# A change to a kernel

A Trainium2 kernel in raw Bass. Each change is traced through the code before it is run; then its result is given, and at the end why.

## The inputs

The reference program's inputs, by name, type and shape:

~~~text
x: float32 [32, 256, 256]
ctx_1024: float32 [32, 256, 256]
itok_Bx1xSx1_0_63: int32 [32, 1, 256, 1]
L0_attn_Wq: float32 [256, 1024]
L0_attn_Wk: float32 [256, 256]
L0_attn_Wv: float32 [256, 256]
L0_attn_Wo: float32 [1024, 256]
L0_xattn_ln_q_w: float32 [256]
L0_xattn_ln_q_b: float32 [256]
L0_xattn_w_q: float32 [256, 256]
L0_xattn_b_q: float32 [256]
L0_xattn_ln_k_w: float32 [256]
L0_xattn_ln_k_b: float32 [256]
L0_xattn_w_k: float32 [256, 256]
L0_xattn_b_k: float32 [256]
L0_xattn_ln_v_w: float32 [256]
L0_xattn_ln_v_b: float32 [256]
L0_xattn_w_v: float32 [256, 256]
L0_xattn_b_v: float32 [256]
L0_xattn_ln_o_w: float32 [256]
L0_xattn_ln_o_b: float32 [256]
L0_xattn_w_o: float32 [256, 256]
L0_xattn_b_o: float32 [256]
L0_ffn_w_gate: float32 [1024, 256]
L0_ffn_w_up: float32 [1024, 256]
L0_ffn_w_down: float32 [256, 1024]
~~~

## The kernel

This version passes the check below. Parts that the changes do not touch are left out, as marked.

~~~python
from contextlib import ExitStack
import numpy as np
import concourse.bass as bass
from concourse import mybir
ALU = mybir.AluOpType
ACT = mybir.ActivationFunctionType
F32 = mybir.dt.float32
BF16 = mybir.dt.bfloat16
F32R = mybir.dt.float32r
I32 = mybir.dt.int32
AX_X = mybir.AxisListType.X
P = 128
B, L, D = 32, 256, 256
TT = L // P
KT = D // P
H, KV, HD = 16, 4, 64
PAIRS = H // 2
# ... lines 18 to 20 left out
K1 = L - WIN
INNER = 1024
IC = INNER // P
MAGIC = 12582912.0
# ... lines 25 to 34 stand in the diff
    x2_ready=2, out_ready=2,
    C_mm=1, NX_mm=1, KV_mm=2, QX_mm=1, KXT_mm=1, QXT_mm=1, SX0_mm=4, SX1_mm=8, TX0_mm=4, TX1_mm=8,
    OX_mm=4, BX_mm=2, NO_mm=1, PO_mm=1,
    cellq_ready=1, pen_ready=2, mask_ready=2, cT_ready=1, nT_ready=1, kx_raw=2, vx_ready=2, qx_raw=1,
# ... lines 39 to 41 left out
    XQ_mm=1, G_mm=4, U_mm=4, HT_mm=2, D_mm=1, quant_x=6, xq_shift=2, xq_ready=1, xs_tanh=1, xs_half=1,
    xqT_ready=1, tanh_ready=4, gate_ready=4, h_ready=4, quant_h=10, hq_shift=2, hq_ready=2, hqT_ready=2, y3_ready=2,
)
# ... lines 45 to 68 stand in the diff
FEED = ("quant_x", "XQ", "quant_h", "G", "U", "HT", "D", "y3_stats", "y3_apply")
def of_self(step):
    return step[0] in SELF
def of_head(step):
    return step[0] in ("X", "kT", "V") or (step[0] == "proj" and step[2] < 2) or (step[0] == "qT" and step[1] < 2)
def of_keys(step):
    return step[0] in KEYS or (step[0] == "KX" and step[1] < 2)
def of_feed(step):
    return step[0] in FEED
STEPS = dict(
# ... lines 79 to 83 left out
    last=[x for x in BODY if not of_self(x) and not of_keys(x)],
    final=[x for x in BODY if of_feed(x)],
)
def at(name, batch, k=0):
    return (batch + CREDIT) * COUNT[name] + (k + 1)
def landed(name, batch):
    return (batch + CREDIT + 1) * COUNT[name]
def build(nc, a, out):
    with ExitStack() as ctx:
        def sb(name, shape, dt=F32):
            return ctx.enter_context(nc.sbuf_tensor(name, shape, dt))
        sem = {name: ctx.enter_context(nc.semaphore(name)) for name in COUNT}
# ... lines 96 to 101 left out
        psum = [ctx.enter_context(nc.psum_tensor(f"bank{i}", [P, 512], F32)) for i in range(8)]
        QKV = (2 * KV + H) * HD
        w_hi = sb("w_hi", [P, KT, QKV], F32R)
# ... lines 105 to 111 stand in the diff
        ropex = sb("ropex", [P, 2, 2, TT, XD])
        pen0 = sb("pen0", [P, P])
        pen1 = sb("pen1", [P, K1])
# ... lines 115 to 119 left out
        ident = sb("ident", [P, P])
# ... lines 121 to 126 left out
        x_hi = sb("x_hi", [P, KT, L], F32R)
        x_lo = sb("x_lo", [P, KT, L], F32R)
        xtok = sb("xtok", [P, TT, D])
        ctxt = sb("ctxt", [P, TT, D])
        cellk = sb("cellk", [P, L], I32)
        cellq = sb("cellq", [P, TT], I32)
        cellqf = sb("cellqf", [P, TT])
# ... lines 134 to 143 stand in the diff
        precs = sb("precs", [P, 2 * H])
        pT = sb("pT", [P, 2, 2, TT, L])
        oT = sb("oT", [P, PAIRS, L])
        bn = sb("bn", [P, 6, TT, 6])
# ... lines 148 to 183 left out
        xq = hq[:, 0:TT * D].rearrange("p (t n) -> p t n", t=TT)
        hqT = sb("hqT", [P, TT, IC, P], BF16)
        y3 = sb("y3", [P, TT, D])
        kx_tok, qx_tok = nx, y2
        turn = [pTx[:].rearrange("p s h c n -> p (s h c n)")[:, n * 4 * D:(n + 1) * 4 * D].rearrange("p (c t n) -> p c t n", c=2, t=TT)
                for n in range(2)]
        stage = [prob[:].rearrange("p s c n -> p (s c n)"), oT[:].rearrange("p h n -> p (h n)"),
                 pTx[:, 0:2, :, :, :].rearrange("p t h c n -> p (t h c n)")[:, 0:2048]]
        raw_w = [hh[:].rearrange("p t n -> p (t n)")[:, 0:QKV], pT[:].rearrange("p s c k n -> p (s c k n)")[:, 0:QKV]]
        ones = qx[:, 0, 0:P]
        bwide = px0[:].rearrange("p c h n -> p (c h n)").rearrange("p (c k n) -> p c k n", c=4, k=KT)
        LN = [y, x1, o_tok, y2]
        first_loads = [
            (raw_w[0], a["wqkv"][0:P, :]), (raw_w[1], a["wqkv"][P:2 * P, :]),
# ... lines 198 to 204 stand in the diff
            (wo[:], a["wo"].rearrange("(k p) n -> p k n", p=P)),
            (wqx[:], a["wqx"].rearrange("(k p) n -> p k n", p=P)),
            (wkvx[:], a["wkvx"].rearrange("(k p) n -> p k n", p=P)),
# ... lines 208 to 211 left out
        ] + [(brow[:, n, :], a["b_" + c].rearrange("(a n) -> a n", a=1).to_broadcast([P, D])) for n, c in enumerate("qkvo")]
# ... lines 213 to 223 left out
        def _(sp):
# ... lines 225 to 236 left out
                sp.wait_ge(sem["x_hi"], at("x_hi", b - 1))
                sp.wait_ge(sem["x_lo"], at("x_lo", b - 1))
                sp.dma_start(xT[:], xT_dram[:, :, bass.ds(b * L, L)]).then_inc(sem["xT_loaded"], 16)
            def load_xtok(b):
                sp.wait_ge(sem["y_ready"], at("y_ready", b - 1))
# ... lines 242 to 248 left out
            for dst, src in flat_loads:
                sp.dma_start(dst, src).then_inc(weights_loaded, 16)
# ... lines 251 to 272 left out
        def _(pe):
            mm = nc.tensor.matmul
            def transposes(bank, blocks):
# ... lines 276 to 285 stand in the diff
                return last
            def run(phase, bm, br):
                head = phase in ("second", "third", "body")
                bh = 0 if phase == "first" else bm + 1 if head else None
# ... lines 290 to 292 left out
                for step in STEPS[phase]:
                    kind, args = step[0], step[1:]
                    if kind == "proj":
                        t, c = args
                        b = bm if c == 2 else bh
                        if c < 2 and t == 0:
                            pe.wait_ge(sem["x_hi"], at("x_hi", b))
                            pe.wait_ge(sem["x_lo"], at("x_lo", b))
                        if (t, c) == (0, 0):
                            pe.wait_ge(sem["rot_prod"], at("rot_prod", b - 1, 17))
                        else:
                            pe.wait_ge(sem["rot_prod"], at("rot_prod", b, 3 * (2 * c + t) - 1))
                        if (t, c) in ((1, 0), (0, 1)):
                            pe.wait_ge(sem["v_new"], at("v_new", b, 2 * c + t - 1))
                        parts = ((x_hi, w_hi), (x_lo, w_hi), (x_hi, w_lo))
                        for i in range(KT * 3):
                            k, (xs, ws) = i // 3, parts[i % 3]
                            last = mm(psum[BANKS["proj"]][:], xs[:, k, t * P:(t + 1) * P], ws[:, k, c * 512:(c + 1) * 512],
# ... lines 311 to 361 stand in the diff
                        n = 2 * p + q
                        pe.wait_ge(sem["p_norm"], at("p_norm", bm, n))
                        pe.wait_ge(sem["pT_ready"], at("pT_ready", bm, n - 1))
                        transposes(psum[BANKS["T"]], [prob[:, n % 4, c, k * P:(k + 1) * P] for c in range(2) for k in range(TT)])\
                            .then_inc(sem["T_mm"], 1)
                    elif kind == "O":
                        p, = args
# ... lines 369 to 385 stand in the diff
                        pe.wait_ge(sem["oT_ready"], at("oT_ready", br, PAIRS - 1))
                        if phase != "last":
                            pe.wait_ge(sem["q_ready"], at("q_ready", bm, 1))
                        for t in range(TT):
                            for k in range(PAIRS):
                                last = mm(psum[BANKS["W"]][:, t * D:(t + 1) * D], oT[:, k, t * P:(t + 1) * P], wo[:, k, :],
                                          start=k == 0, stop=k == PAIRS - 1)
                        last.then_inc(sem["W_mm"], 1)
# ... lines 394 to 409 left out
                    elif kind == "KV":
# ... lines 411 to 417 left out
                        for k in range(KT):
                            last = mm(psum[7][:], cT[:, k, t * P:(t + 1) * P], wkvx[:, k, :], start=k == 0, stop=k == KT - 1)
                        last.then_inc(sem["KV_mm"], 1)
                    elif kind == "QX":
                        pe.wait_ge(sem["nT_ready"], at("nT_ready", br))
                        for t in range(TT):
                            for k in range(KT):
                                last = mm(psum[7][:, t * D:(t + 1) * D], nT[:, k, t * P:(t + 1) * P], wqx[:, k, :],
# ... lines 426 to 474 left out
                    elif kind == "OX":
# ... lines 476 to 482 left out
                        for blk, kt, first, last_ in ((0, 0, True, True), (1, 0, True, False), (2, 1, False, True)):
                            col = P if blk else 0
                            for h in range(4):
                                last = mm(psum[7][32 * h:32 * h + 32, col:col + P], vx[:, kt, 4 * t + h, :],
# ... lines 487 to 495 left out
                    elif kind == "PO":
                        pe.wait_ge(sem["noT_ready"], at("noT_ready", br))
                        for t in range(TT):
                            for k in range(KT):
                                last = mm(psum[7][:, t * D:(t + 1) * D], noT[:, k, t * P:(t + 1) * P], wox[:, k, :],
# ... lines 501 to 508 left out
                    elif kind == "G":
# ... lines 510 to 515 left out
                        for k in range(KT):
                            last = mm(psum[BANKS["G"]][:], xqT[:, k, t * P:(t + 1) * P], wg16[:, k, c * 512:(c + 1) * 512],
                                      start=k == 0, stop=k == KT - 1)
                        last.then_inc(sem["G_mm"], 1)
                    elif kind == "U":
# ... lines 521 to 525 left out
                        for k in range(KT):
                            last = mm(psum[BANKS["U"]][:], xqT[:, k, t * P:(t + 1) * P], wu16[:, k, c * 512:(c + 1) * 512],
# ... lines 528 to 539 left out
                    elif kind == "D":
                        pe.wait_ge(sem["hqT_ready"], at("hqT_ready", bf, 1))
                        for t in range(TT):
                            for k in range(IC):
                                last = mm(psum[7][:, t * D:(t + 1) * D], hqT[:, t, k, :], wd16[:, k, :],
# ... lines 545 to 564 left out
        def _(dve):
# ... lines 566 to 585 left out
            def quant_h(b, t):
                dve.wait_ge(sem["h_ready"], at("h_ready", b, 2 * t + 1))
                v.tensor_reduce(hs[:, 0, t:t + 1], hh[:, t, :], AX_X, ALU.max, apply_absolute_value=True).then_inc(sem["quant_h"], 1)
                dve.wait_ge(sem["quant_h"], at("quant_h", b, 5 * t))
                v.tensor_scalar(hs[:, 1, t:t + 1], hs[:, 0, t:t + 1], ax[:, 6, t:t + 1], EPS, ALU.mult, ALU.max).then_inc(sem["quant_h"], 1)
                dve.wait_ge(sem["quant_h"], at("quant_h", b, 5 * t + 1))
                v.reciprocal(hs[:, 2, t:t + 1], hs[:, 1, t:t + 1]).then_inc(sem["quant_h"], 1)
                dve.wait_ge(sem["quant_h"], at("quant_h", b, 5 * t + 2))
                v.tensor_scalar(hs[:, 3, t:t + 1], hs[:, 2, t:t + 1], 127.0, ax[:, 6, t:t + 1], ALU.mult, ALU.mult).then_inc(sem["quant_h"], 1)
                dve.wait_ge(sem["quant_h"], at("quant_h", b, 5 * t + 3))
                v.tensor_scalar(hh[:, t, :], hh[:, t, :], hs[:, 3, t:t + 1], MAGIC, ALU.mult, ALU.add).then_inc(sem["hq_shift"], 1)
                v.tensor_scalar(hs[:, 5, t:t + 1], hs[:, 1, t:t + 1], 1.0 / 127.0, wk1[:, 2:3], ALU.mult, ALU.mult).then_inc(sem["quant_h"], 1)
                dve.wait_ge(sem["hq_shift"], at("hq_shift", b, t))
                dve.wait_ge(sem["HT_mm"], at("HT_mm", b, t - 1))
                v.tensor_scalar(hq[:], hh[:, t, :], MAGIC, 127.0, ALU.subtract, ALU.min).then_inc(sem["hq_ready"], 1)
            def run(phase, bm, br):
                head = phase in ("second", "third", "body")
                bh = 0 if phase == "first" else bm + 1 if head else None
# ... lines 604 to 606 left out
                for step in STEPS[phase]:
                    kind, args = step[0], step[1:]
                    if kind == "X":
                        dve.wait_ge(sem["x_hi"], at("x_hi", bh))
                        v.tensor_tensor(x_lo[:], xT[:], x_hi[:].bitcast(F32), ALU.subtract).then_inc(sem["x_lo"], 1)
                    elif kind == "proj":
                        t, c = args
                        b = bm if c == 2 else bh
                        n = 2 * c + t
                        heads = 8 if c else KV
                        bank = psum[BANKS["proj"]][:, 0:heads * HD].rearrange("p (h a n) -> p h a n", h=heads, a=2)
                        cosine = rope[:, 0, t:t + 1, :].to_broadcast([P, heads, HD])
                        sine = rope[:, 1, t:t + 1, :].to_broadcast([P, heads, HD])
# ... lines 620 to 626 stand in the diff
                        for a_ in range(2):
                            lo = a_ * HD // 2
                            v.tensor_tensor(by_sin[:, :, lo:lo + HD // 2], bank[:, :, 1 - a_, :], sine[:, :, lo:lo + HD // 2],
                                            ALU.mult).then_inc(sem["rot_prod"], 1)
                        if c == 0:
# ... lines 632 to 646 stand in the diff
                        dve.wait_ge(sem["p_exp"], at("p_exp", bm, 2 * n + 1))
                        v.reciprocal(precs[:, 2 * n:2 * n + 2], psums[:, 2 * n:2 * n + 2]).then_inc(sem["p_recip"], 1)
                    elif kind == "W":
                        dve.wait_ge(sem["xtok_loaded"], landed("xtok_loaded", br))
                        dve.wait_ge(sem["W_mm"], at("W_mm", br))
                        v.tensor_tensor(y[:], psum[BANKS["W"]][:].rearrange("p (t n) -> p t n", t=TT), xtok[:], ALU.add)\
                            .then_inc(sem["y_ready"], 1)
                    elif kind == "y_stats":
                        dve.wait_ge(sem["y_ready"], at("y_ready", br))
                        ln_stats(LN_Y, br)
                    elif kind == "ctx_stats":
                        dve.wait_ge(sem["ctx_loaded"], landed("ctx_loaded", bk))
                        for t in range(TT):
                            v.bn_stats(bn[:, LN_CTX, t, :], ctxt[:, t, :]).then_inc(sem["ctx_stats"], 1)
                        for t in range(TT):
                            dve.wait_ge(sem["ctx_stats"], at("ctx_stats", bk, t))
# ... lines 663 to 668 left out
                    elif kind == "ctx_apply":
                        dve.wait_ge(sem["ctx_rstd"], at("ctx_rstd", bk))
                        for t in range(TT):
                            v.tensor_scalar(ncx[:, t, :], ctxt[:, t, :], mv[:, LN_CTX, t, 0:1], rstd[:, LN_CTX, t:t + 1],
                                            ALU.subtract, ALU.mult).then_inc(sem["nc_ready"], 1)
# ... lines 674 to 703 left out
                    elif kind == "SX0":
# ... lines 705 to 709 left out
                        for h in range(4):
                            v.tensor_tensor_reduce(out=px0[:, t % 2, h, :], in0=psum[BANKS["SX"]][:, h * P:(h + 1) * P],
                                                   in1=mask0[:], scale=-1.0, scalar=3.0e38, op0=ALU.add, op1=ALU.min,
                                                   accum_out=nmx[:, 0, 4 * t + h:4 * t + h + 1]).then_inc(sem["sx0_neg"], 1)
                    elif kind == "SX1":
# ... lines 715 to 718 left out
                        for c in range(2):
                            h = 4 * t + 2 * hf + c
                            v.tensor_tensor_reduce(out=px1[:, n % 3, c, WIN:L], in0=psum[BANKS["SX"]][:, c * K1:(c + 1) * K1],
                                                   in1=mask1[:], scale=-1.0, scalar=3.0e38, op0=ALU.add, op1=ALU.min,
                                                   accum_out=nmx[:, 1, h:h + 1]).then_inc(sem["sx1_neg"], 1)
# ... lines 724 to 759 left out
                        v.tensor_reduce(amx[:], x2[:], AX_X, ALU.max, apply_absolute_value=True).then_inc(sem["quant_x"], 1)
                        dve.wait_ge(sem["quant_x"], at("quant_x", bf, 0))
                        v.tensor_scalar(ax[:, 0, :], amx[:], EPS, None, ALU.max).then_inc(sem["quant_x"], 1)
                        dve.wait_ge(sem["quant_x"], at("quant_x", bf, 1))
                        v.reciprocal(ax[:, 1, :], ax[:, 0, :]).then_inc(sem["quant_x"], 1)
                        dve.wait_ge(sem["quant_x"], at("quant_x", bf, 2))
                        v.tensor_scalar(ax[:, 2, :], ax[:, 1, :], 127.0, None, ALU.mult).then_inc(sem["quant_x"], 1)
                        dve.wait_ge(sem["quant_x"], at("quant_x", bf, 3))
# ... lines 768 to 770 left out
                        v.tensor_scalar(ax[:, 3, :], ax[:, 0, :], 1.0 / 127.0, None, ALU.mult).then_inc(sem["quant_x"], 1)
# ... lines 772 to 775 left out
                        dve.wait_ge(sem["quant_x"], at("quant_x", bf, 4))
                        v.tensor_scalar(ax[:, 4, :], ax[:, 3, :], wk1[:, 0:1], None, ALU.mult).then_inc(sem["xs_tanh"], 1)
                        v.tensor_tensor(ax[:, 5, :], ax[:, 3, :], ax[:, 3, :], ALU.mult).then_inc(sem["quant_x"], 1)
                        dve.wait_ge(sem["quant_x"], at("quant_x", bf, 5))
# ... lines 780 to 790 left out
                        v.scalar_tensor_tensor(out=part, in0=part, scalar=1.0, in1=psum[BANKS["G"]][:], op0=ALU.add, op1=ALU.mult)\
# ... lines 792 to 794 left out
                        v.tensor_tensor(part, part, psum[BANKS["U"]][:], ALU.mult).then_inc(sem["h_ready"], 1)
# ... lines 796 to 813 left out
                            v.bn_stats(bn[:, LN_Y3, t, :], y3[:, t, :]).then_inc(sem["y3_stats"], 1)
                        for t in range(TT):
                            dve.wait_ge(sem["y3_stats"], at("y3_stats", bf, t))
# ... lines 817 to 851 left out
            for n in range(3):
                dve.wait_ge(pre_dve, 27 + n)
                v.tensor_scalar(stage[n], stage[n], MAGIC, 1.0, ALU.subtract, ALU.min).then_inc(pre_dve, 1)
            for n, dst in enumerate((wg16, wu16, wd16)):
                dve.wait_ge(pre_dve, 30 + n)
                v.tensor_scalar(dst[:].rearrange("p k n -> p (k n)"), stage[n], -1.0, None, ALU.max).then_inc(pre_dve, 1)
# ... lines 858 to 867 left out
        def _(act):
            def run(phase, bm, br):
                head = phase in ("second", "third", "body")
                bh = 0 if phase == "first" else bm + 1 if head else None
# ... lines 872 to 874 left out
                for step in STEPS[phase]:
                    kind, args = step[0], step[1:]
                    if kind == "X":
# ... lines 878 to 916 stand in the diff
                        nc.scalar.copy(pT[:, p % 2, :, :, q * P:(q + 1) * P].rearrange("p c k n -> p (c k) n"),
                                       psum[BANKS["T"]][:].rearrange("p (c n) -> p c n", c=4)).then_inc(sem["pT_ready"], 1)
                    elif kind == "O":
                        u, = args
                        act.wait_ge(sem["O_mm"], at("O_mm", bm, u))
                        nc.scalar.copy(oT[:, u, :], psum[BANKS["O"]][:, 0:L]).then_inc(sem["oT_ready"], 1)
                    elif kind == "C":
                        act.wait_ge(sem["C_mm"], at("C_mm", bk))
                        act.wait_ge(sem["KV_mm"], at("KV_mm", bk - 1, 1))
                        nc.scalar.copy(cT[:], psum[7][:].rearrange("p (k n) -> p k n", k=KT)).then_inc(sem["cT_ready"], 1)
                    elif kind == "NX":
                        act.wait_ge(sem["NX_mm"], at("NX_mm", br))
                        act.wait_ge(sem["PO_mm"], at("PO_mm", br - 1))
                        nc.scalar.copy(nT[:], psum[7][:].rearrange("p (k n) -> p k n", k=KT)).then_inc(sem["nT_ready"], 1)
                    elif kind == "NO":
                        act.wait_ge(sem["NO_mm"], at("NO_mm", br))
                        act.wait_ge(sem["QX_mm"], at("QX_mm", br))
                        nc.scalar.copy(noT[:], psum[7][:].rearrange("p (k n) -> p k n", k=KT)).then_inc(sem["noT_ready"], 1)
                    elif kind == "KXT":
                        act.wait_ge(sem["KXT_mm"], at("KXT_mm", bk))
                        act.wait_ge(sem["kx_ready"], at("kx_ready", bk - 1, 3))
                        nc.scalar.copy(kxT[:], psum[7][:].rearrange("p (k n) -> p k n", k=KT)).then_inc(sem["kxT_ready"], 1)
                    elif kind == "QXT":
                        act.wait_ge(sem["QXT_mm"], at("QXT_mm", br))
                        act.wait_ge(sem["SX1_mm"], at("SX1_mm", br - 1, 7))
                        nc.scalar.copy(qx[:], psum[7][:].rearrange("p (k n) -> p k n", k=KT)).then_inc(sem["qxT_ready"], 1)
                    elif kind == "SX0":
# ... lines 944 to 946 left out
                        for h in range(4):
                            i = 4 * t + h
                            act.wait_ge(sem["sx0_neg"], at("sx0_neg", br, i))
                            nc.scalar.activation(px0[:, t % 2, h, :], px0[:, t % 2, h, :], ACT.Exp, bias=nmx[:, 0, i:i + 1],
                                                 scale=-1.0, accum_out=sumx[:, 0, i:i + 1]).then_inc(sem["px0_exp"], 1)
                    elif kind == "SX1":
                        t, hf = args
                        n = 2 * t + hf
                        for c in range(2):
                            i = 2 * n + c
                            act.wait_ge(sem["sx1_neg"], at("sx1_neg", br, i))
                            nc.scalar.activation(px1[:, n % 3, c, WIN:L], px1[:, n % 3, c, WIN:L], ACT.Exp,
                                                 bias=nmx[:, 1, i:i + 1], scale=-1.0, accum_out=sumx[:, 1, i:i + 1])\
# ... lines 960 to 988 left out
        def _(pool):
            g = nc.gpsimd
            def ln_rstd(b, n):
                pool.wait_ge(sem["ln_mv"], at("ln_mv", b, 2 * n + 1))
                pool.sem_inc(waits_passed, 1)
                g.tensor_scalar(veps[:, n, :], mv[:, n, :, 1], EPS, None, ALU.add).then_inc(sem["ln_eps"], 1)
# ... lines 995 to 1001 left out
            def run(phase, bm, br):
                head = phase in ("second", "third", "body")
                bh = 0 if phase == "first" else bm + 1 if head else None
# ... lines 1005 to 1007 left out
                for step in STEPS[phase]:
                    kind, args = step[0], step[1:]
                    if kind == "proj":
                        t, c = args
# ... lines 1012 to 1027 stand in the diff
                        pool.sem_inc(waits_passed, 1)
                        g.tensor_copy(v_sb[:], v_new[:]).then_inc(sem["v_ready"], 1)
                    elif kind == "R":
                        p, q = args
                        n = 2 * p + q
                        pool.wait_ge(sem["p_recip"], at("p_recip", bm, n))
                        g.tensor_tensor(prob[:, n % 4, :, :], prob[:, n % 4, :, :],
                                        precs[:, 2 * n:2 * n + 2].unsqueeze(2).to_broadcast([P, 2, L]), ALU.mult)\
                            .then_inc(sem["p_norm"], 1)
                    elif kind == "y_stats":
                        ln_rstd(br, LN_Y)
                    elif kind == "ctx_stats":
                        pool.wait_ge(sem["ctx_mv"], at("ctx_mv", bk, 1))
                        pool.sem_inc(waits_passed, 1)
                        g.tensor_scalar(veps[:, LN_CTX, :], mv[:, LN_CTX, :, 1], EPS, None, ALU.add).then_inc(sem["ctx_eps"], 1)
                        pool.wait_ge(sem["ctx_eps"], at("ctx_eps", bk))
                        g.tensor_tensor(rstd[:, LN_CTX, :], veps[:, LN_CTX, :], minus_half[:], ALU.pow).then_inc(sem["ctx_rstd"], 1)
                    elif kind == "y_apply":
# ... lines 1046 to 1050 left out
                    elif kind == "y3_stats":
                        pool.wait_ge(sem["y3_mv"], at("y3_mv", bf, 1))
                        pool.sem_inc(waits_passed, 1)
                        g.tensor_scalar(veps[:, LN_Y3, :], mv[:, LN_Y3, :, 1], EPS, None, ALU.add).then_inc(sem["y3_eps"], 1)
                        pool.wait_ge(sem["y3_eps"], at("y3_eps", bf))
                        g.tensor_tensor(rstd[:, LN_Y3, :], veps[:, LN_Y3, :], minus_half[:], ALU.pow).then_inc(sem["y3_rstd"], 1)
                    elif kind == "x1_apply":
                        pool.wait_ge(sem["nx_ready"], at("nx_ready", br, 1))
                        g.tensor_tensor(x1[:], x1[:], brow[:, 3:4, :].to_broadcast([P, TT, D]), ALU.add).then_inc(sem["x1b_ready"], 1)
# ... lines 1060 to 1099 left out
def rope_table(n, dim, first, interleaved):
    inv = (np.float32(1.0) / np.power(np.float32(10000.0), np.arange(0, dim, 2, dtype=np.float32) / np.float32(dim))).astype(np.float32)
    freqs = (np.arange(first, first + n, dtype=np.float32)[:, None] * inv[None, :]).astype(np.float32)
    emb = np.repeat(freqs, 2, axis=-1) if interleaved else np.concatenate([freqs, freqs], axis=-1)
    emb = emb.astype(np.float64).T
    return np.cos(emb), np.sin(emb)
def by_token(table):
    return table.reshape(TT, P, -1).transpose(1, 0, 2).reshape(P, -1)
def constants():
    f = lambda x: np.ascontiguousarray(x, dtype=np.float32)
# ... lines 1110 to 1116 stand in the diff
    ropex = []
    for first, scale in ((WIN, 1.0), (0, 0.25)):
        cx, sx = rope_table(L, XD, first, True)
        ropex += [by_token(cx.T * scale), by_token(sx.T * sg * scale)]
    q, k = np.arange(L)[:, None], np.arange(L)[None, :]
    bad = ((k > q) | (k // WIN < q // WIN - 1)).astype(np.float32)
    own_head = np.repeat(np.eye(8), XD, axis=0)
    return dict(own_head=f(own_head), rope=f(rope), alibi=f(alibi), ropex=f(np.concatenate(ropex, axis=1)),
                pen0=f(bad[0:P, 0:P]), pen1=f(bad[P:, WIN:]))
def kernel(**inputs):
    import concourse.bacc as bacc
    from concourse.bass_utils import run_bass_kernel_spmd as launch
    t = {k: np.asarray(v) for k, v in inputs.items()}
    x = t["x"].reshape(B * L, D)
    xa = lambda n: t["L0_xattn_" + n]
# ... lines 1132 to 1138 stand in the diff
        wg=t["L0_ffn_w_gate"].T, wu=t["L0_ffn_w_up"].T, wd=t["L0_ffn_w_down"].T,
        **constants(),
    )
    arrays = {k: np.ascontiguousarray(v) for k, v in arrays.items()}
    nc = bacc.Bacc("TRN2", target_bir_lowering=False, num_devices=1)
    aps = {k: nc.dram_tensor(f"in_{k}", v.shape, mybir.dt.from_np(v.dtype), kind="ExternalInput").ap() for k, v in arrays.items()}
# ... lines 1145 to 1148 left out
~~~

## The check

Each version is built for the chip and then run in the instruction-level simulator with its race detector on. The run must end, and the outputs must be finite and agree with the reference within bounds. A version can fail by a data race, a semaphore race, a deadlock, NaN or inf, wrong values, a read of memory that it has not written, or a refusal by the build. The simulator fills memory that was never written with NaN and refuses most reads of bytes that still belong to an earlier tile.

## Change 1, to the kernel above

~~~diff
--- before.py
+++ after.py
@@ -25,10 +25,12 @@
 BIG = 1.0e30
 EPS = 1e-5
 CREDIT = 2
+FACTOR = (1.0, 2.0 ** -1, 2.0 ** -4, 2.0 ** -5)
+HEAD_ORDER = [8 * (j // 4) + j % 4 + 4 * c for j in range(PAIRS) for c in range(2)]
 COUNT = dict(
     xT_loaded=16, xtok_loaded=16, ctx_loaded=16, cell_loaded=32, stored=16,
-    proj_mm=6, kT_mm=4, qT_mm=8, S_mm=16, T_mm=16, O_mm=8, W_mm=1,
-    x_hi=1, x_lo=1, v_new=2, v_ready=1, rot_prod=18, rot_sum=6, rot_hi=6, rot_lo=6, k_ready=4, q_ready=8,
+    proj_mm=6, kT_mm=1, qT_mm=4, S_mm=8, T_mm=16, O_mm=8, W_mm=1,
+    x_hi=1, x_lo=1, v_new=2, v_ready=1, rot_prod=18, rot_sum=6, k_ready=1, q_ready=4,
     s_neg=32, p_exp=32, p_recip=16, p_norm=16, pT_ready=16, oT_ready=8, y_ready=1,
     ln_stats=8, ln_mv=8, ln_eps=4, ln_rstd=4, ctx_stats=2, ctx_mv=2, ctx_eps=1, ctx_rstd=1,
     y3_stats=2, y3_mv=2, y3_eps=1, y3_rstd=1, x1_ready=2, x1b_ready=1, nc_ready=2, nx_ready=2, no_ready=2,
@@ -45,24 +47,22 @@
 LN_Y, LN_X1, LN_O, LN_Y2, LN_Y3, LN_CTX = range(6)
 BANKS = dict(S=(0, 1), T=2, proj=3, kT=4, qT=4, O=4, W=4, SX=5, G=5, TX=6, U=6, chain=7)
 BODY = [
-    ('S', 0, 0), ('quant_x',), ('S', 0, 1), ('R', 0, 0), ('W',), ('qT', 2), ('y_stats',), ('S', 1, 0), ('XQ',),
-    ('R', 0, 1), ('G', 0, 0), ('y_apply',), ('U', 0, 0), ('T', 0, 0), ('S', 1, 1), ('R', 1, 0), ('S', 2, 0),
-    ('x1_apply',), ('G', 0, 1), ('qT', 3), ('T', 0, 1), ('proj', 0, 2), ('NX',), ('U', 0, 1), ('R', 1, 1),
-    ('proj', 1, 2), ('T', 1, 0), ('quant_h', 0), ('O', 0), ('QX',), ('G', 1, 0), ('S', 2, 1), ('q_turn',),
-    ('T', 1, 1), ('qT', 4), ('U', 1, 0), ('R', 2, 0), ('HT', 0), ('G', 1, 1), ('R', 2, 1), ('S', 3, 0), ('QXT',),
-    ('U', 1, 1), ('R', 3, 0), ('T', 2, 0), ('O', 1), ('S', 3, 1), ('SX0', 0), ('T', 2, 1), ('R', 3, 1), ('qT', 5),
-    ('quant_h', 1), ('T', 3, 0), ('SX1', 0, 0), ('T', 3, 1), ('TX0', 0), ('O', 2), ('SX1', 0, 1), ('HT', 1),
-    ('TX1', 0, 0), ('S', 4, 0), ('SX0', 1), ('KX', 2), ('R', 4, 0), ('S', 4, 1), ('S', 5, 0), ('qT', 6),
-    ('SX1', 1, 0), ('ctx_stats',), ('D',), ('TX1', 0, 1), ('O', 3), ('SX1', 1, 1), ('R', 4, 1), ('TX0', 1), ('X',),
-    ('T', 4, 0), ('OX', 0), ('TX1', 1, 0), ('S', 5, 1), ('SX0', 2), ('KX', 3), ('R', 5, 0), ('T', 4, 1),
-    ('TX1', 1, 1), ('S', 6, 0), ('SX1', 2, 0), ('proj', 0, 0), ('T', 5, 0), ('R', 5, 1), ('TX0', 2), ('S', 6, 1),
-    ('SX1', 2, 1), ('y3_stats',), ('qT', 7), ('TX1', 2, 0), ('proj', 1, 0), ('SX0', 3), ('T', 5, 1), ('OX', 1),
-    ('S', 7, 0), ('TX1', 2, 1), ('SX1', 3, 0), ('proj', 0, 1), ('R', 6, 0), ('SX1', 3, 1), ('TX0', 3), ('O', 4),
-    ('OX', 2), ('TX1', 3, 0), ('S', 7, 1), ('R', 6, 1), ('TX1', 3, 1), ('ctx_apply',), ('mask',), ('T', 6, 0),
-    ('O', 5), ('OX', 3), ('BX', 0), ('R', 7, 0), ('kT', 0), ('BX', 1), ('o_stats',), ('kT', 1), ('T', 6, 1), ('C',),
-    ('R', 7, 1), ('o_apply',), ('O', 6), ('T', 7, 0), ('NO',), ('kT', 2), ('PO',), ('proj', 1, 1), ('KV', 0),
-    ('kT', 3), ('T', 7, 1), ('y3_apply',), ('KV', 1), ('k_turn',), ('y2_stats',), ('qT', 0), ('y2_apply',), ('O', 7),
-    ('qT', 1), ('KXT',), ('KX', 0), ('KX', 1), ('V',),
+    ('quant_x',), ('S', 0), ('R', 0, 0), ('W',), ('y_stats',), ('XQ',), ('R', 0, 1), ('G', 0, 0), ('y_apply',),
+    ('U', 0, 0), ('T', 0, 0), ('S', 1), ('R', 1, 0), ('x1_apply',), ('G', 0, 1), ('T', 0, 1), ('proj', 0, 2), ('NX',),
+    ('U', 0, 1), ('R', 1, 1), ('proj', 1, 2), ('T', 1, 0), ('quant_h', 0), ('O', 0), ('QX',), ('G', 1, 0), ('S', 2),
+    ('q_turn',), ('T', 1, 1), ('qT', 2), ('U', 1, 0), ('R', 2, 0), ('HT', 0), ('G', 1, 1), ('R', 2, 1), ('QXT',),
+    ('U', 1, 1), ('R', 3, 0), ('T', 2, 0), ('O', 1), ('S', 3), ('SX0', 0), ('T', 2, 1), ('R', 3, 1), ('quant_h', 1),
+    ('T', 3, 0), ('SX1', 0, 0), ('T', 3, 1), ('TX0', 0), ('O', 2), ('SX1', 0, 1), ('HT', 1), ('TX1', 0, 0),
+    ('SX0', 1), ('KX', 2), ('R', 4, 0), ('S', 4), ('qT', 3), ('SX1', 1, 0), ('ctx_stats',), ('D',), ('TX1', 0, 1),
+    ('O', 3), ('SX1', 1, 1), ('R', 4, 1), ('TX0', 1), ('X',), ('T', 4, 0), ('OX', 0), ('TX1', 1, 0), ('S', 5),
+    ('SX0', 2), ('KX', 3), ('R', 5, 0), ('T', 4, 1), ('TX1', 1, 1), ('SX1', 2, 0), ('proj', 0, 0), ('T', 5, 0),
+    ('R', 5, 1), ('TX0', 2), ('S', 6), ('SX1', 2, 1), ('y3_stats',), ('TX1', 2, 0), ('proj', 1, 0), ('SX0', 3),
+    ('T', 5, 1), ('OX', 1), ('TX1', 2, 1), ('SX1', 3, 0), ('proj', 0, 1), ('R', 6, 0), ('SX1', 3, 1), ('TX0', 3),
+    ('O', 4), ('OX', 2), ('TX1', 3, 0), ('S', 7), ('R', 6, 1), ('TX1', 3, 1), ('ctx_apply',), ('mask',), ('T', 6, 0),
+    ('O', 5), ('OX', 3), ('BX', 0), ('R', 7, 0), ('BX', 1), ('o_stats',), ('T', 6, 1), ('proj', 1, 1), ('C',),
+    ('R', 7, 1), ('o_apply',), ('kT',), ('O', 6), ('T', 7, 0), ('NO',), ('PO',), ('KV', 0), ('T', 7, 1),
+    ('y3_apply',), ('KV', 1), ('k_turn',), ('y2_stats',), ('qT', 0), ('y2_apply',), ('O', 7), ('qT', 1), ('KXT',),
+    ('KX', 0), ('KX', 1), ('V',),
 ]
 SELF = ("X", "proj", "kT", "qT", "S", "R", "T", "O", "V")
 KEYS = ("ctx_stats", "ctx_apply", "C", "KV", "k_turn", "mask", "KXT")
@@ -105,7 +105,7 @@
         w_lo = sb("w_lo", [P, KT, QKV], F32R)
         wo = sb("wo", [P, PAIRS, D])
         rope = sb("rope", [P, 2, TT, HD])
-        alibi = sb("alibi", [P, 2, L])
+        alibi = sb("alibi", [P, 2, 2, L])
         wqx = sb("wqx", [P, KT, D])
         wkvx = sb("wkvx", [P, KT, 2 * D])
         wox = sb("wox", [P, KT, D])
@@ -134,10 +134,10 @@
         v_new = sb("v_new", [P, TT, KV * HD])
         v_sb = sb("v_sb", [P, TT, KV * HD])
         rot = sb("rot", [P, 3, 512])
-        ktok = sb("ktok", [P, TT, KV, 3 * HD], F32R)
-        qtok = sb("qtok", [P, TT, 8, 2 * HD], F32R)
-        kk = sb("kk", [P, 2, KV, L], F32R)
-        qq = sb("qq", [P, 3, 2, L], F32R)
+        ktok = sb("ktok", [P, TT, KV * HD])
+        qtok = sb("qtok", [P, TT, 8 * HD])
+        kk = sb("kk", [P, 2, L])
+        qq = sb("qq", [P, 4, 2, L])
         prob = sb("prob", [P, 4, 2, L])
         nmax = sb("nmax", [P, 2 * H])
         psums = sb("psums", [P, 2 * H])
@@ -198,7 +198,7 @@
             (rope[:].rearrange("p c t n -> p (c t n)"), a["rope"]),
         ]
         flat_loads = [
-            (alibi[:].rearrange("p h n -> p (h n)"), a["alibi"]),
+            (alibi[:].rearrange("p a c n -> p (a c n)"), a["alibi"]),
             (stage[0].rearrange("p (k n) -> p k n", k=KT), a["wg"].rearrange("(k p) n -> p k n", p=P)),
             (stage[1].rearrange("p (k n) -> p k n", k=KT), a["wu"].rearrange("(k p) n -> p k n", p=P)),
             (stage[2].rearrange("p (k n) -> p k n", k=IC), a["wd"].rearrange("(k p) n -> p k n", p=P)),
@@ -276,10 +276,6 @@
                 for n, src in enumerate(blocks):
                     last = nc.tensor.transpose(bank[:, n * P:(n + 1) * P], src, ident[:])
                 return last
-            def transposes_r(bank, blocks):
-                for n, src in enumerate(blocks):
-                    last = nc.tensor.transpose(bank[:, n * P:(n + 1) * P], src.bitcast(F32), ident[:])
-                return last
             def transposes16(bank, blocks):
                 for n, src in enumerate(blocks):
                     last = nc.tensor.transpose(bank[:].bitcast(BF16)[:, n * P:(n + 1) * P], src, ident16[:])
@@ -311,51 +307,34 @@
                                       start=i == 0, stop=i == KT * 3 - 1)
                         last.then_inc(sem["proj_mm"], 1)
                     elif kind == "kT":
-                        i, = args
-                        t, h = i % 2, i // 2
-                        pe.wait_ge(sem["rot_lo"], at("rot_lo", bh, t))
-                        if i == 0:
-                            pe.wait_ge(sem["oT_ready"], at("oT_ready", bh - 1, PAIRS - 3))
-                        elif i == 1:
-                            pe.wait_ge(sem["k_ready"], at("k_ready", bh, 0))
-                        elif i == 2:
-                            pe.wait_ge(sem["k_ready"], at("k_ready", bh, 1))
-                            pe.wait_ge(sem["oT_ready"], at("oT_ready", bh - 1, PAIRS - 2))
-                        else:
-                            pe.wait_ge(sem["k_ready"], at("k_ready", bh, 2))
-                        transposes_r(psum[BANKS["kT"]], [ktok[:, t, g, c * HD:c * HD + P] for g in (2 * h, 2 * h + 1) for c in range(2)])\
+                        pe.wait_ge(sem["rot_sum"], at("rot_sum", bh, 1))
+                        pe.wait_ge(sem["oT_ready"], at("oT_ready", bh - 1, 5))
+                        transposes(psum[BANKS["kT"]], [ktok[:, t, h * P:(h + 1) * P] for h in range(2) for t in range(TT)])\
                             .then_inc(sem["kT_mm"], 1)
                     elif kind == "qT":
+                        u, = args
+                        b = bh if u < 2 else bm
+                        if u % 2 == 0:
+                            pe.wait_ge(sem["rot_sum"], at("rot_sum", b, 3 if u < 2 else 5))
+                        if u < 2:
+                            pe.wait_ge(sem["oT_ready"], at("oT_ready", b - 1, 6 + u))
+                        else:
+                            pe.wait_ge(sem["oT_ready"], at("oT_ready", b, 2 * u - 4))
+                        transposes(psum[BANKS["qT"]], [qtok[:, t, (2 * (u % 2) + m) * P:(2 * (u % 2) + m + 1) * P]
+                                                       for m in range(2) for t in range(TT)]).then_inc(sem["qT_mm"], 1)
+                    elif kind == "S":
                         p, = args
-                        b = bh if p < 2 else bm
-                        if p % 4 == 0:
-                            pe.wait_ge(sem["rot_lo"], at("rot_lo", b, 3 if p < 4 else 5))
+                        u, m = p // 2, p % 2
+                        if m == 0:
+                            pe.wait_ge(sem["q_ready"], at("q_ready", bm, u))
                         if p == 0:
-                            pe.wait_ge(sem["k_ready"], at("k_ready", b, 3))
-                        elif p == 1:
-                            pe.wait_ge(sem["q_ready"], at("q_ready", b, 0))
-                            pe.wait_ge(sem["oT_ready"], at("oT_ready", b - 1, PAIRS - 1))
-                        elif p == 2:
-                            pe.wait_ge(sem["y_ready"], at("y_ready", b - 1))
-                            pe.wait_ge(sem["q_ready"], at("q_ready", b, 1))
-                        elif p == 3:
-                            pe.wait_ge(sem["q_ready"], at("q_ready", b, 2))
-                        else:
-                            pe.wait_ge(sem["oT_ready"], at("oT_ready", b, p - 4))
-                        transposes_r(psum[BANKS["qT"]], [qtok[:, t, 2 * (p % 4) + c, :] for c in range(2) for t in range(TT)])\
-                            .then_inc(sem["qT_mm"], 1)
-                    elif kind == "S":
-                        p, q = args
-                        n = 2 * p + q
-                        if q == 0:
-                            pe.wait_ge(sem["q_ready"], at("q_ready", bm, p))
-                        if n == 0:
-                            pe.wait_ge(sem["k_ready"], at("k_ready", bm, 3))
-                        pe.wait_ge(sem["s_neg"], at("s_neg", bm, 2 * n - 3))
-                        for c in range(2):
-                            for i in range(2):
-                                last = mm(psum[BANKS["S"][n % 2]][:, c * L:(c + 1) * L], qq[:, p % 3, c, q * P:(q + 1) * P],
-                                          kk[:, i, p // 2, :], start=i == 0, stop=i == 1)
+                            pe.wait_ge(sem["k_ready"], at("k_ready", bm))
+                        pe.wait_ge(sem["s_neg"], at("s_neg", bm, 4 * p - 1))
+                        for q in range(2):
+                            for c in range(2):
+                                half = slice(c * HD, (c + 1) * HD)
+                                last = mm(psum[BANKS["S"][c]][:, q * L:(q + 1) * L], qq[half, u, m, q * P:(q + 1) * P],
+                                          kk[half, p // 4, :], start=True, stop=True)
                         last.then_inc(sem["S_mm"], 1)
                     elif kind == "T":
                         p, q = args
@@ -369,17 +348,21 @@
                         if p == 0:
                             pe.wait_ge(sem["v_ready"], at("v_ready", bm))
                         pe.wait_ge(sem["pT_ready"], at("pT_ready", bm, 2 * p + 1))
-                        if p <= PAIRS - 4:
-                            pe.wait_ge(sem["q_ready"], at("q_ready", bm, p + 3))
+                        if p == 0:
+                            pe.wait_ge(sem["y_ready"], at("y_ready", bm - 1))
+                        elif p == 1:
+                            pe.wait_ge(sem["q_ready"], at("q_ready", bm, 2))
+                        elif p == 3:
+                            pe.wait_ge(sem["q_ready"], at("q_ready", bm, 3))
                         elif head and p == PAIRS - 2:
-                            pe.wait_ge(sem["k_ready"], at("k_ready", bh, 1))
+                            pe.wait_ge(sem["k_ready"], at("k_ready", bh))
                         elif head and p == PAIRS - 1:
                             pe.wait_ge(sem["q_ready"], at("q_ready", bh, 0))
                         else:
                             pe.wait_ge(sem["oT_ready"], at("oT_ready", bm, p - 1))
                         for k in range(TT):
                             for c in range(2):
-                                last = mm(psum[BANKS["O"]][c * HD:(c + 1) * HD, 0:L], v_sb[:, k, (p // 2) * HD:(p // 2 + 1) * HD],
+                                last = mm(psum[BANKS["O"]][c * HD:(c + 1) * HD, 0:L], v_sb[:, k, (2 * (p // 4) + c) * HD:(2 * (p // 4) + c + 1) * HD],
                                           pT[:, p % 2, c, k, :], start=k == 0, stop=k == TT - 1)
                         last.then_inc(sem["O_mm"], 1)
                     elif kind == "W":
@@ -620,7 +603,7 @@
                         by_cos = rot[:, n % 2, 0:heads * HD].rearrange("p (h n) -> p h n", h=heads)
                         by_sin = rot[:, 2, 0:heads * HD].rearrange("p (h n) -> p h n", h=heads)
                         dve.wait_ge(sem["proj_mm"], at("proj_mm", b, n))
-                        dve.wait_ge(sem["rot_lo"], at("rot_lo", b, n - 2))
+                        dve.wait_ge(sem["rot_sum"], at("rot_sum", b, n - 2))
                         v.tensor_tensor(by_cos, psum[BANKS["proj"]][:, 0:heads * HD].rearrange("p (h n) -> p h n", h=heads), cosine,
                                         ALU.mult).then_inc(sem["rot_prod"], 1)
                         dve.wait_ge(sem["rot_sum"], at("rot_sum", b, n - 1))
@@ -632,15 +615,16 @@
                             dve.wait_ge(sem["v_ready"], at("v_ready", b - 1))
                             v.tensor_copy(v_new[:, t, :], psum[BANKS["proj"]][:, KV * HD:2 * KV * HD]).then_inc(sem["v_new"], 1)
                     elif kind == "S":
-                        p, q = args
-                        n = 2 * p + q
-                        dve.wait_ge(sem["S_mm"], at("S_mm", bm, n))
+                        p, = args
+                        dve.wait_ge(sem["S_mm"], at("S_mm", bm, p))
                         dve.sem_inc(waits_passed, 1)
-                        for c in range(2):
-                            v.tensor_tensor_reduce(out=prob[:, n % 4, c, :], in0=psum[BANKS["S"][n % 2]][:, c * L:(c + 1) * L],
-                                                   in1=alibi[:, c, :], scale=-2.0 ** -p, scalar=3.0e38,
-                                                   op0=ALU.add, op1=ALU.min, accum_out=nmax[:, 2 * n + c:2 * n + c + 1])\
-                                .then_inc(sem["s_neg"], 1)
+                        for q in range(2):
+                            for c in range(2):
+                                i = 4 * p + 2 * q + c
+                                v.tensor_tensor_reduce(out=prob[:, (2 * p + q) % 4, c, :], in0=psum[BANKS["S"][c]][:, q * L:(q + 1) * L],
+                                                       in1=alibi[:, p % 2, c, :], scale=-FACTOR[p // 2], scalar=3.0e38,
+                                                       op0=ALU.add, op1=ALU.min, accum_out=nmax[:, i:i + 1])\
+                                    .then_inc(sem["s_neg"], 1)
                     elif kind == "R":
                         p, q = args
                         n = 2 * p + q
@@ -878,39 +862,24 @@
                         act.wait_ge(sem["xT_loaded"], landed("xT_loaded", bh))
                         act.wait_ge(sem["proj_mm"], at("proj_mm", bh - 1, 5))
                         nc.scalar.copy(x_hi[:], xT[:]).then_inc(sem["x_hi"], 1)
-                    elif kind == "proj":
-                        t, c = args
-                        b = bm if c == 2 else bh
-                        n = 2 * c + t
-                        act.wait_ge(sem["rot_sum"], at("rot_sum", b, n))
-                        if c == 0:
-                            nc.scalar.copy(ktok[:, t, :, :].rearrange("p g (a n) -> p g a n", a=3)[:, :, 0::2, :],
-                                           rot[:, n % 2, 0:KV * HD].rearrange("p (g a n) -> p g a n", g=KV, a=1)
-                                           .to_broadcast([P, KV, 2, HD])).then_inc(sem["rot_hi"], 1)
-                        else:
-                            nc.scalar.copy(qtok[:, t, :, 0:HD], rot[:, n % 2, :].rearrange("p (h n) -> p h n", h=8))\
-                                .then_inc(sem["rot_hi"], 1)
                     elif kind == "kT":
-                        i, = args
-                        t, h = i % 2, i // 2
-                        act.wait_ge(sem["kT_mm"], at("kT_mm", bh, i))
-                        nc.scalar.copy(kk[:, :, 2 * h:2 * h + 2, t * P:(t + 1) * P].rearrange("p c g n -> p g c n"),
-                                       psum[BANKS["kT"]][:].rearrange("p (g c n) -> p g c n", g=2, c=2)).then_inc(sem["k_ready"], 1)
+                        act.wait_ge(sem["kT_mm"], at("kT_mm", bh))
+                        nc.scalar.copy(kk[:], psum[BANKS["kT"]][:].rearrange("p (h n) -> p h n", h=2)).then_inc(sem["k_ready"], 1)
                     elif kind == "qT":
+                        u, = args
+                        b = bh if u < 2 else bm
+                        act.wait_ge(sem["qT_mm"], at("qT_mm", b, u))
+                        nc.scalar.activation(qq[:, u, :, :], psum[BANKS["qT"]][:].rearrange("p (m n) -> p m n", m=2), ACT.Copy,
+                                             scale=0.125 / FACTOR[u]).then_inc(sem["q_ready"], 1)
+                    elif kind == "S":
                         p, = args
-                        b = bh if p < 2 else bm
-                        act.wait_ge(sem["qT_mm"], at("qT_mm", b, p))
-                        nc.scalar.activation(qq[:, p % 3, :, :], psum[BANKS["qT"]][:].rearrange("p (c n) -> p c n", c=2), ACT.Copy,
-                                             scale=2.0 ** p / 8.0).then_inc(sem["q_ready"], 1)
-                    elif kind == "S":
-                        p, q = args
-                        n = 2 * p + q
-                        for c in range(2):
-                            i = 2 * n + c
-                            act.wait_ge(sem["s_neg"], at("s_neg", bm, i))
-                            nc.scalar.activation(prob[:, n % 4, c, :], prob[:, n % 4, c, :], ACT.Exp,
-                                                 bias=nmax[:, i:i + 1], scale=-1.0, accum_out=psums[:, i:i + 1])\
-                                .then_inc(sem["p_exp"], 1)
+                        for q in range(2):
+                            for c in range(2):
+                                i = 4 * p + 2 * q + c
+                                act.wait_ge(sem["s_neg"], at("s_neg", bm, i))
+                                nc.scalar.activation(prob[:, (2 * p + q) % 4, c, :], prob[:, (2 * p + q) % 4, c, :], ACT.Exp,
+                                                     bias=nmax[:, i:i + 1], scale=-1.0, accum_out=psums[:, i:i + 1])\
+                                    .then_inc(sem["p_exp"], 1)
                     elif kind == "T":
                         p, q = args
                         act.wait_ge(sem["T_mm"], at("T_mm", bm, 2 * p + q))
@@ -1012,16 +981,9 @@
                         b = bm if c == 2 else bh
                         n = 2 * c + t
                         width = 512 if c else KV * HD
-                        total = rot[:, n % 2, 0:width]
+                        total = ktok[:, t, :] if c == 0 else qtok[:, t, :]
                         pool.wait_ge(sem["rot_prod"], at("rot_prod", b, 3 * n + 2))
-                        g.tensor_tensor(total, total, rot[:, 2, 0:width], ALU.add).then_inc(sem["rot_sum"], 1)
-                        pool.wait_ge(sem["rot_hi"], at("rot_hi", b, n))
-                        if c == 0:
-                            g.tensor_tensor(ktok[:, t, :, HD:2 * HD], total.rearrange("p (g n) -> p g n", g=KV),
-                                            ktok[:, t, :, 0:HD].bitcast(F32), ALU.subtract).then_inc(sem["rot_lo"], 1)
-                        else:
-                            g.tensor_tensor(qtok[:, t, :, HD:2 * HD], total.rearrange("p (h n) -> p h n", h=8),
-                                            qtok[:, t, :, 0:HD].bitcast(F32), ALU.subtract).then_inc(sem["rot_lo"], 1)
+                        g.tensor_tensor(total, rot[:, n % 2, 0:width], rot[:, 2, 0:width], ALU.add).then_inc(sem["rot_sum"], 1)
                     elif kind == "V":
                         pool.wait_ge(sem["v_new"], at("v_new", bh, 1))
                         pool.wait_ge(sem["O_mm"], at("O_mm", bh - 1, PAIRS - 1))
@@ -1110,7 +1072,7 @@
     cos, sin = rope_table(L, HD, 0, False)
     sgn = np.where(np.arange(HD) < HD // 2, -1.0, 1.0)
     rope = np.concatenate([by_token(cos.T), by_token(sin.T * sgn)], axis=1)
-    slopes = np.array([(2.0 ** -0.5) ** (i + 1) for i in range(2)], dtype=np.float32)
+    slopes = np.array([2.0 ** (-0.5 - m / 2 - 2 * c) for m in range(2) for c in range(2)], dtype=np.float32)
     rel = (np.arange(L)[None, :] - np.arange(P)[:, None]).astype(np.float32)
     alibi = (slopes[:, None, None] * rel[None]).transpose(1, 0, 2).reshape(P, -1)
     sg = np.where(np.arange(XD) % 2 == 0, -1.0, 1.0)
@@ -1132,7 +1094,8 @@
     gb = np.stack([xa(f"ln_{n}_{c}").reshape(D) for n in "qkvo" for c in "wb"])
     arrays = dict(
         x=x, xT=x.T, ctx=t["ctx_1024"].reshape(B * L, D), cell=t["itok_Bx1xSx1_0_63"].reshape(B * L),
-        wqkv=np.concatenate([t["L0_attn_Wk"], t["L0_attn_Wv"], t["L0_attn_Wq"]], axis=1), wo=t["L0_attn_Wo"],
+        wqkv=np.concatenate([t["L0_attn_Wk"], t["L0_attn_Wv"], t["L0_attn_Wq"].reshape(D, H, HD)[:, HEAD_ORDER].reshape(D, H * HD)], axis=1),
+        wo=t["L0_attn_Wo"].reshape(H, HD, D)[HEAD_ORDER].reshape(H * HD, D),
         wqx=xa("w_q").T, wkvx=np.concatenate([xa("w_k").T, xa("w_v").T], axis=1), wox=xa("w_o").T,
         gb=gb.reshape(8, KT, P).transpose(2, 0, 1).reshape(P, 8 * KT),
         b_q=xa("b_q"), b_k=xa("b_k"), b_v=xa("b_v"), b_o=xa("b_o"),
~~~

### Trace

1. The diff in order:
 - Constants: `FACTOR` and `HEAD_ORDER` are new. `COUNT` changes `kT_mm`, `k_ready` to 1, `qT_mm`, `q_ready` to 4, `S_mm` to 8; `rot_hi`, `rot_lo` go.
 - `BODY`: `S` takes one index, `kT` none, `qT` runs 0..3.
 - Buffers: `alibi` gains a dimension; `ktok`, `qtok`, `kk`, `qq` become plain fp32 and change shape. The alibi load follows.
 - PE: `transposes_r` is removed; `kT`, `qT`, `S` are rewritten (banks 4, 0, 1) and the waits of `O` (bank 4) and its `v_sb` slice change.
 - DVE: `proj` waits on `rot_sum` instead of `rot_lo`; `S` does four reductions.
 - ACT: the hi copies are removed; `kT`, `qT`, `S` change.
 - Pool: one add writes `ktok` or `qtok`.
 - Host: slopes, and the column and row order of `wqkv` and `wo`.

2. Head mapping. `HEAD_ORDER` puts head 8*(p//4) + p%4 + 4c in pair p, half c. Its key group is 2*(p//4) + c. The `v_sb` slice uses that group, and `kk[half, p // 4, :]` holds it, because 128-column block h of `ktok` carries groups 2h and 2h+1. Pair 5, half 1 gives head 13, group 3. Query block 2*(u%2)+m equals p%4, so `qq[half, u, m]` is right.

3. Slopes. Pair 0 has heads 0 and 4, exponents -0.5 and -2.5; the table gives those. Pair 2 has head 2, exponent -1.5, which is -0.5 times `FACTOR[1]` = 2^-1. Pair 4, head 8, is -4.5, matching 2^-4. Pair 6, head 10, is -5.5, matching 2^-5. The `0.125 / FACTOR[u]` on the query cancels the factor on the score. The values agree.

4. Do the `S` matmuls collide in PSUM? Half c=0 uses rows 0 to 63 and bank 0 only; half c=1 uses rows 64 to 127 and bank 1 only. The Trainium skill's PSUM page warns of two row tiles in one bank, which does not happen here. The second `start=True` in a bank clears only bits, and no group stays open. `S(p)` waits for `s_neg` at 4p-1, so all four reductions of p-1 are done: p=0 needs the previous batch's 32, p=7 needs 28 of its own batch. Operands are fp32 on both sides and start at the same partition.

5. Is `prob` overwritten while `T` reads it? `S(p)` writes slots (2p)%4 and (2p+1)%4, last read by `T(p-2, *)`. In `BODY`, T(0,1) stands before S(2), T(1,1) before S(3), T(5,1) before S(7), T(6,1) before the next S(0). DVE waits `S_mm`, and the TensorE page states that matmuls complete in program order, so these reads are over.

6. Token buffers. `ktok[:, t, :]` is written by Pool after `rot_prod`, which follows `proj_mm`, which PE issues after the previous `kT`. `qtok` for c=2 comes after `qT` 0 and 1; for c=1 it comes after `qT` 3. The sum order n = 0,1,2,3 then 4,5 agrees with waits at 1, 3 and 5. DVE's wait on `rot_sum` at n-2 protects the `rot` slot and n-1 protects `rot[:, 2]`. `kk` and the four slots of `qq` are rewritten only after a transpose that PE issues behind the last `S` using them. Closed.

7. Bank 4 in a middle body. The PE order is W, O0, qT2, O1, O2, qT3, O3, O4, O5, kT, O6, qT0, O7, qT1. O0 waits `y_ready` of bm-1; qT2 waits `oT_ready` 0; O1 waits `q_ready` 2; O2 waits `oT_ready` 1; qT3 waits `oT_ready` 2; O3 waits `q_ready` 3; O4 and O5 wait `oT_ready` 3 and 4; kT waits `oT_ready` 5; O6 waits `k_ready`; qT0 waits `oT_ready` 6; O7 waits `q_ready` 0 of bh; qT1 waits `oT_ready` 7; the next W waits `q_ready` 1. Each write follows the previous reader as long as every O step is present.

8. What about the phase without O? `of_head` selects X, proj c<2, kT, qT 0 and 1, and V. `bh = 0 if phase == "first"` is the only place that gives batch 0 these steps. The filter line for "first" is left out, but `O` uses `bm`, and no batch before 0 exists to supply one. So bank 4 there sees kT, qT0, qT1 with no O between.

9. Run qT1 with u=1, b=0. `if u % 2 == 0` is false, so there is no `rot_sum` wait. Then `pe.wait_ge(sem["oT_ready"], at("oT_ready", b - 1, 6 + u))` asks for (-1+2)*8 + 8 = 16. The semaphore must already hold its credit of 2*8 = 16 for batch -1, since no `oT` copy precedes. The wait passes at once. The four transposes then write all 512 columns of bank 4.

10. Who reads bank 4 then? ACT's qT0 waits `qT_mm` at 0 and copies `psum[BANKS["qT"]][:]` into `qq[:, 0, :, :]`, incrementing `q_ready`. PE waits for no `q_ready` between qT0 and qT1: the removed line `pe.wait_ge(sem["q_ready"], at("q_ready", b, 0))` did that, and its stand-in is on O7, which is absent here. PE queue order orders PE alone, not ACT's read. `y2_apply` and O7, the only entries between them in `BODY`, belong to earlier batches, so no other step of batch 0 helps.

11. The pair kT then qT0 has the same gap. qT0 waits `rot_sum` 3 and `oT_ready` at (1)*8 + 7 = 15, both possible before ACT copies kT. The removed wait on `k_ready` 3 closed it; its stand-in is on O6. Key steps may stand between them in the first phase, but that does not affect the finding in step 10.

12. The later handover from qT1 to O0 of batch 0 is ordered: O0 waits `pT_ready` 1, which ACT raises after its in-order qT1 copy. The `S` row tiles and the `BODY` slot order hold too. The forecast is that the detector reports a PE write in bank 4 unordered with the ACT read of qT0 (or kT) in the prologue. The same overlap may also spoil `qq`, but the unordered access is met first. No wait cycle was found, and the on-chip buffers shrink overall.

Verdict before the run: it fails with a data race (chance of passing: 5 in 100).

### Result

The version failed with a data race.

~~~text
PsumBankConflict: PSUM bank conflict (core 0): PE WRITE(bank4) and the earlier Activation READ(bank4) both use PSUM bank 4, partitions 0-31, and nothing orders them: the earlier instruction is Activation instruction #2 and engine PE is only synchronized with Activation instructions through #1.
Prior Instruction I-4570 : ACT TensorCopy wait:S[kT_mm]>=3 out=[dt.float32@kk_set:[[512, 128], [1, 512]]] in=[dt.float32@bank4_set:[[512, 128], [1, 512]]]  update:S[k_ready]++1
Current Instruction I-329 :  PE Matmult wait:S[oT_ready]>=15 out=[dt.float32@bank4_set:[[512, 128], [1, 128]]] in=[dt.float32@ident_set:[[128, 128], [1, 128]], dt.float32@qtok_set:[[1024, 128], [1, 128]]] start_tensor_calc=True stop_tensor_calc=True is_transpose=True tile_size=(128, 128) tile_position=(0, 0) 
~~~

## Trying a fix

Step 11 found it: the PE write waiting `oT_ready>=15` is qT0, and the Activation read raising `k_ready` is the kT copy. Step 10's qT1 gap is the same slip. Both transposes need ACT's preceding copy, waited for at themselves because O6 and O7 are absent.

~~~diff
--- before.py
+++ after.py
@@ -319,4 +319,8 @@
                         if u < 2:
                             pe.wait_ge(sem["oT_ready"], at("oT_ready", b - 1, 6 + u))
+                            if u == 0:
+                                pe.wait_ge(sem["k_ready"], at("k_ready", b))
+                            else:
+                                pe.wait_ge(sem["q_ready"], at("q_ready", b, 0))
                         else:
                             pe.wait_ge(sem["oT_ready"], at("oT_ready", b, 2 * u - 4))
~~~

For batch 0, qT0 waits `k_ready` 3 and qT1 waits `q_ready` 9, so each bank 4 write follows the ACT copy before it. In later batches O6 and O7 already wait for these counts, so the new waits repeat them. ACT needs only the earlier transpose, so no cycle arises. No buffer or count changes. The remaining risk is a hidden fault in left-out lines, or wrong values from the new head order. Chance of passing: 85 in 100.

The patched version deadlocked.

~~~text
DeadlockException: Deadlock detected!
simulate(): machine quiescent with 22 timeline(s) still parked — deadlock:
  core 0 I-191: parked on SemWait { wait: SyncWait { sync_type: semaphore, id: 146, ant_name: Some("C_mm"), wait_mode: sem_ge_imm, wait_value: Some(3), wait_reg: None }, receive_overhead_ns: 0 }
  core 0 I-2920: parked on SemWait { wait: SyncWait { sync_type: semaphore, id: 121, ant_name: Some("p_exp"), wait_mode: sem_ge_imm, wait_value: Some(78), wait_reg: None }, receive_overhead_ns: 7 }
  core 0 I-2922: parked on DeviceAcquire { device: Engine { engine: DVE, component: WAIT_STAGE }, role: OTHER, parts: DeviceParts { mask: 65535, mode: 0 } }
  core 0 I-445: parked on SemWait { wait: SyncWait { sync_type: semaphore, id: 123, ant_name: Some("p_norm"), wait_mode: sem_ge_imm, wait_value: Some(39), wait_reg: None }, receive_overhead_ns: 12 }
[cut]
~~~

### A second try, on top of the first

The conflict reported first is gone; the run now stops at another fault, one that step 12 missed. `p_exp>=78` is (0+2)*32+14, the wait of `R(3,0)` on DVE for batch 0, n=6. The 14th exponential belongs to `S(3)`, but the new `BODY` lists `R(3,0)` before `S(3)`. ACT's exponential waits for `s_neg`, which DVE raises only in `S(3)`, behind its own parked wait. `p_norm>=39` is 2*16+7: PE in `T(3,0)` waits for that same R. The message names no engines for these two and is cut; the `C_mm` wait is likely a follower on SP. Merging S(p,0) and S(p,1) at the later place caused it. `R(4,0)` before `S(4)` is the same slip. Each R has to follow its S; moving R alone leaves the slot order of `prob` untouched.

~~~diff
--- before.py
+++ after.py
@@ -52,7 +52,7 @@
     ('U', 0, 1), ('R', 1, 1), ('proj', 1, 2), ('T', 1, 0), ('quant_h', 0), ('O', 0), ('QX',), ('G', 1, 0), ('S', 2),
     ('q_turn',), ('T', 1, 1), ('qT', 2), ('U', 1, 0), ('R', 2, 0), ('HT', 0), ('G', 1, 1), ('R', 2, 1), ('QXT',),
-    ('U', 1, 1), ('R', 3, 0), ('T', 2, 0), ('O', 1), ('S', 3), ('SX0', 0), ('T', 2, 1), ('R', 3, 1), ('quant_h', 1),
+    ('U', 1, 1), ('T', 2, 0), ('O', 1), ('S', 3), ('R', 3, 0), ('SX0', 0), ('T', 2, 1), ('R', 3, 1), ('quant_h', 1),
     ('T', 3, 0), ('SX1', 0, 0), ('T', 3, 1), ('TX0', 0), ('O', 2), ('SX1', 0, 1), ('HT', 1), ('TX1', 0, 0),
-    ('SX0', 1), ('KX', 2), ('R', 4, 0), ('S', 4), ('qT', 3), ('SX1', 1, 0), ('ctx_stats',), ('D',), ('TX1', 0, 1),
+    ('SX0', 1), ('KX', 2), ('S', 4), ('R', 4, 0), ('qT', 3), ('SX1', 1, 0), ('ctx_stats',), ('D',), ('TX1', 0, 1),
     ('O', 3), ('SX1', 1, 1), ('R', 4, 1), ('TX0', 1), ('X',), ('T', 4, 0), ('OX', 0), ('TX1', 1, 0), ('S', 5),
     ('SX0', 2), ('KX', 3), ('R', 5, 0), ('T', 4, 1), ('TX1', 1, 1), ('SX1', 2, 0), ('proj', 0, 0), ('T', 5, 0),
~~~

DVE now reduces `S(3)` and `S(4)` before it waits for their exponentials, so both cycles are broken. The R steps keep their order n, so the counts of `p_recip` and `p_norm` stay valid, and each still precedes its T. The other pairs of S and R, T and O stand in the right order. What remains is a hidden race or wrong value in steps that the run had not reached, or in left-out lines. Chance of passing: 83 in 100.

The patched version passed the check.

The run confirms the patch on all three points together: the waits at qT0 and qT1, `R(3,0)` after `S(3)`, and `R(4,0)` after `S(4)`. It was not run on a chip. No run tested the qT1 wait or the `R(4,0)` move alone. The patch cures both faults and keeps the merged `S`; `R(3,0)` gives up its place ahead of `T(2,0)` and `O(1)`. "Likely a follower on SP" guessed at left-out lines. The first try put the remaining risk in left-out lines or wrong values, but the deadlock stood in the printed `BODY`.

## Why change 1 failed

PE and ScalarE must not use one PSUM bank and quadrant unordered; the Trainium skill's PSUM page says that the hardware raises `PSUM_COLLISION` and does not stall. Before the change, `qT` itself waited for `k_ready` 3 and `q_ready` 0. A chip would be harmed whenever the two accesses overlap; that is not run.

The second fault follows from in-order engines: a step that waits for another engine must stand behind its own engine's step that feeds that wait. Before the change, `('S', 3, 0)` and `('S', 4, 0)` stood ahead of their R.

The trace in hindsight. The forecast of a data race was right, and steps 8 to 11 decided it: the prologue has no `O`, so the waits moved onto `O` vanish there and the credit satisfies the `oT_ready` waits; the `rot_sum` wait of `qT` 0 does not order ACT's `kT` copy. Step 11 has the reported pair. Step 12 lists `qT` 0's read first and `kT`'s in brackets; the `kT` copy was the one met. The gap of step 10, `qT` 1 over ACT's copy of `qT` 0, is also waited for in the patched version.

Step 12's "No wait cycle was found" did not hold up: the first fault hid a deadlock in the new `BODY`. Step 5 compared S with T in that list, but no step compared S with R.

Step 8 rested on the left-out first-phase filter, and step 9's starting value of 16 on unprinted credit lines; the reported access, with PE synchronized only through Activation instruction #1, supports both.

To carry over. When a change moves a wait for a shared buffer or PSUM bank from one step kind onto a neighbouring kind, replay each phase that omits that neighbour, with the credited semaphore values, and check that each write is still ordered after the previous reader. When it also merges or moves steps in a shared order list, check on each engine that a step stands behind those steps of the same engine that its waits need, directly or through other engines.
